# Moving the transposed row maxima from the shared PSUM bank 6 into spare columns of bank 0, and re-placing the waits that guard bank 6

A Trainium2 kernel in raw Bass, reviewed for correctness before it was run.

## The reference

~~~python
import numpy as np
import jax
import jax.numpy as jnp
def _softmax(x, axis=-1):
    return jax.nn.softmax(x, axis=axis)
def _gelu(x):
    return jax.nn.gelu(x, approximate=True)
def _silu(x):
    return jax.nn.silu(x)
def _sigmoid(x):
    return jax.nn.sigmoid(x)
def _layernorm(x, axis=-1, eps=1e-05):
    m = jnp.mean(x, axis=axis, keepdims=True)
    v = jnp.var(x, axis=axis, keepdims=True)
    return (x - m) / jnp.sqrt(v + eps)
def _scatter_add(tgt, idx, src, axis=0):
    return tgt.at[idx].add(src)
def _segment_sum(src, seg, n):
    return jax.ops.segment_sum(src, seg, n)
kernel_name = 'mk_flamingo_gated_d1_seqx_r8_6bb5d5'
def setup_inputs(seed: int=0):
    np.random.seed(seed)
    _w = jnp.asarray
    def _rec_inputs():
        import jax
        import jax.numpy as jnp
        _rk = jax.random.key(seed)
        x = -1.394e-06 + 0.9999 * jax.random.normal(jax.random.fold_in(_rk, 1), (64, 128, 128), jnp.float32)
        _lenS = 128 - jax.random.randint(jax.random.fold_in(_rk, 7), (64,), 0, max(1, 128 // 4) + 1, jnp.int32)
        _lenS2 = 77 - jax.random.randint(jax.random.fold_in(_rk, 8), (64,), 0, max(1, 77 // 4) + 1, jnp.int32)
        _ctx_1024P = jax.random.normal(jax.random.fold_in(_rk, 11), (64, 16, 128), jnp.float32)
        _ctx_1024c = jax.random.dirichlet(jax.random.fold_in(_rk, 511), 0.3 * jnp.ones((16,), jnp.float32), (64, 77))
        _ctx_1024t = jnp.einsum('bsk,bkd->bsd', _ctx_1024c, _ctx_1024P)
        _ctx_1024t = _ctx_1024t * jax.lax.rsqrt(jnp.mean(jnp.square(_ctx_1024t)) + 1e-12) * 0.953939
        ctx_1024 = -0.000292821 + 1.00034 * (_ctx_1024t + 0.3 * jax.random.normal(jax.random.fold_in(_rk, 611), (64, 77, 128), jnp.float32))
        _validS = jnp.arange(128)[None, :] < _lenS[:, None]
        _validS2 = jnp.arange(77)[None, :] < _lenS2[:, None]
        _causal = jnp.tril(jnp.ones((128, 128), dtype=bool))
        mask_1x1xSxS2_ik0 = jnp.where(jnp.broadcast_to(_validS2[0:1, None, None, :], (1, 1, 128, 77)), 0, 1).astype(jnp.int32)
        _g = jax.random.normal(jax.random.fold_in(_rk, 9001), (2, 1), jnp.float32)
        _g = jnp.sign(_g) * jnp.maximum(jnp.abs(_g), 1.0) + (_g == 0) * 1.0
        g_xattn = _g[0]
        g_ffn = _g[1]
        return (x, ctx_1024, mask_1x1xSxS2_ik0, g_xattn, g_ffn)
    x, ctx_1024, mask_1x1xSxS2_ik0, g_xattn, g_ffn = _rec_inputs()
    def _L0_xattn_setup():
        import jax, jax.numpy as jnp
        import numpy as np
        from math import sqrt
        HEADS = 16
        D_MODEL = 128
        HEAD_DIM = D_MODEL // HEADS
        B, SEQ = (2, 256)
        key = jax.random.key(seed)
        ks = jax.random.split(key, 8)
        k = jax.random.normal(ks[0], (B, SEQ, D_MODEL), dtype=jnp.float32)
        q = jax.random.normal(ks[1], (B, SEQ, D_MODEL), dtype=jnp.float32)
        v = jax.random.normal(ks[2], (B, SEQ, D_MODEL), dtype=jnp.float32)
        mask = jnp.tril(jnp.ones((SEQ, SEQ), dtype=jnp.int32))[None, None, :, :]
        s = 1.0 / sqrt(HEAD_DIM)
        Wq = jax.random.normal(ks[3], (HEAD_DIM, HEAD_DIM), dtype=jnp.float32) * s
        Wk = jax.random.normal(ks[4], (HEAD_DIM, HEAD_DIM), dtype=jnp.float32) * s
        Wv = jax.random.normal(ks[5], (HEAD_DIM, HEAD_DIM), dtype=jnp.float32) * s
        Wo = jax.random.normal(ks[6], (D_MODEL, D_MODEL), dtype=jnp.float32) * (1.0 / sqrt(D_MODEL))
        bo = jax.random.normal(ks[7], (D_MODEL,), dtype=jnp.float32) * 0.01
        return {'key': k, 'query': q, 'value': v, 'mask': mask, 'Wq': Wq, 'Wk': Wk, 'Wv': Wv, 'Wo': Wo, 'bo': bo}
    _L0_xattn_all = _L0_xattn_setup()
    _L0_xattn_in = {k: v for k, v in _L0_xattn_all.items() if k in ('Wq', 'Wk', 'Wv', 'Wo', 'bo')}
    del _L0_xattn_all
    def _L0_ffn_setup():
        import jax, jax.numpy as jnp
        import numpy as np
        D_MODEL = 128
        EXPERT_DIM = 256
        N_EXPERTS = 8
        LN_EPS = 1e-05
        def _bit_quant(W):
            scale = jnp.clip(jnp.mean(jnp.abs(W), axis=-1, keepdims=True), 1e-05, None)
            w_q = jnp.clip(jnp.round(W / scale), -1.0, 1.0) * scale
            return W + jax.lax.stop_gradient(w_q - W)
        key = jax.random.key(seed)
        ks = jax.random.split(key, 7)
        x = jax.random.normal(ks[0], (4, 256, D_MODEL), dtype=jnp.float32)
        shared_w1 = jax.random.normal(ks[1], (EXPERT_DIM, D_MODEL), dtype=jnp.float32) / np.sqrt(EXPERT_DIM)
        shared_w2 = jax.random.normal(ks[2], (D_MODEL, EXPERT_DIM), dtype=jnp.float32) / np.sqrt(D_MODEL)
        expert_w1 = jax.random.normal(ks[3], (N_EXPERTS, EXPERT_DIM, D_MODEL), dtype=jnp.float32) / np.sqrt(EXPERT_DIM)
        expert_w2 = jax.random.normal(ks[4], (N_EXPERTS, D_MODEL, EXPERT_DIM), dtype=jnp.float32) / np.sqrt(D_MODEL)
        router_w = 0.02 * jax.random.normal(ks[5], (N_EXPERTS, D_MODEL), dtype=jnp.float32)
        ln_gamma = jnp.ones((D_MODEL,), dtype=jnp.float32)
        ln_beta = jnp.zeros((D_MODEL,), dtype=jnp.float32)
        return {'x': x, 'shared_w1': shared_w1, 'shared_w2': shared_w2, 'expert_w1': expert_w1, 'expert_w2': expert_w2, 'router_w': router_w, 'ln_gamma': ln_gamma, 'ln_beta': ln_beta}
    _L0_ffn_all = _L0_ffn_setup()
    _L0_ffn_in = {k: v for k, v in _L0_ffn_all.items() if k in ('shared_w1', 'shared_w2', 'expert_w1', 'expert_w2', 'router_w', 'ln_gamma', 'ln_beta')}
    del _L0_ffn_all
    return {'x': x, 'ctx_1024': ctx_1024, 'mask_1x1xSxS2_ik0': mask_1x1xSxS2_ik0, 'g_xattn': g_xattn, 'g_ffn': g_ffn, 'L0_xattn_Wq': _L0_xattn_in['Wq'], 'L0_xattn_Wk': _L0_xattn_in['Wk'], 'L0_xattn_Wv': _L0_xattn_in['Wv'], 'L0_xattn_Wo': _L0_xattn_in['Wo'], 'L0_xattn_bo': _L0_xattn_in['bo'], 'L0_ffn_shared_w1': _L0_ffn_in['shared_w1'], 'L0_ffn_shared_w2': _L0_ffn_in['shared_w2'], 'L0_ffn_expert_w1': _L0_ffn_in['expert_w1'], 'L0_ffn_expert_w2': _L0_ffn_in['expert_w2'], 'L0_ffn_router_w': _L0_ffn_in['router_w'], 'L0_ffn_ln_gamma': _L0_ffn_in['ln_gamma'], 'L0_ffn_ln_beta': _L0_ffn_in['ln_beta']}
def reference(x, ctx_1024, mask_1x1xSxS2_ik0, g_xattn, g_ffn, L0_xattn_Wq, L0_xattn_Wk, L0_xattn_Wv, L0_xattn_Wo, L0_xattn_bo, L0_ffn_shared_w1, L0_ffn_shared_w2, L0_ffn_expert_w1, L0_ffn_expert_w2, L0_ffn_router_w, L0_ffn_ln_gamma, L0_ffn_ln_beta):
    import jax
    import jax.numpy as jnp
    def _L0_xattn_ref(key, query, value, mask, Wq, Wk, Wv, Wo, bo):
        import jax, jax.numpy as jnp
        import numpy as np
        from math import sqrt
        HEADS = 16
        D_MODEL = 128
        HEAD_DIM = D_MODEL // HEADS
        B, SEQ = (2, 256)
        b, q_len, d = query.shape
        k_len = key.shape[1]
        hd = d // HEADS
        k = key.reshape(b, k_len, HEADS, hd)
        q = query.reshape(b, q_len, HEADS, hd)
        v = value.reshape(b, k_len, HEADS, hd)
        k = jnp.einsum('bkhd,ed->bkhe', k, Wk)
        q = jnp.einsum('bqhd,ed->bqhe', q, Wq)
        v = jnp.einsum('bvhd,ed->bvhe', v, Wv)
        product = jnp.einsum('bqhd,bkhd->bhqk', q, k)
        product = jnp.where(mask == 0, jnp.float32(-1e+20), product)
        product = product / jnp.float32(sqrt(hd))
        score = jax.nn.softmax(product, axis=-1)
        out = jnp.einsum('bhqv,bvhd->bqhd', score, v).reshape(b, q_len, d)
        out = out @ Wo.T + bo
        return out
    def _L0_ffn_ref(x, shared_w1, shared_w2, expert_w1, expert_w2, router_w, ln_gamma, ln_beta):
        import jax, jax.numpy as jnp
        import numpy as np
        D_MODEL = 128
        EXPERT_DIM = 256
        N_EXPERTS = 8
        LN_EPS = 1e-05
        def _bit_quant(W):
            scale = jnp.clip(jnp.mean(jnp.abs(W), axis=-1, keepdims=True), 1e-05, None)
            w_q = jnp.clip(jnp.round(W / scale), -1.0, 1.0) * scale
            return W + jax.lax.stop_gradient(w_q - W)
        mu = jnp.mean(x, axis=-1, keepdims=True)
        var = jnp.mean(jnp.square(x - mu), axis=-1, keepdims=True)
        h = (x - mu) / jnp.sqrt(var + LN_EPS) * ln_gamma + ln_beta
        sw1, sw2 = (_bit_quant(shared_w1), _bit_quant(shared_w2))
        shared_out = jax.nn.silu(jnp.einsum('btd,fd->btf', h, sw1)) @ sw2.T
        probs = jax.nn.softmax(h @ router_w.T, axis=-1)
        top_prob = jnp.max(probs, axis=-1)
        top_idx = jnp.argmax(probs, axis=-1)
        ew1, ew2 = (_bit_quant(expert_w1), _bit_quant(expert_w2))
        h1 = jax.nn.silu(jnp.einsum('btd,efd->ebtf', h, ew1))
        eo = jnp.einsum('ebtf,edf->ebtd', h1, ew2)
        gate = jax.nn.one_hot(top_idx, N_EXPERTS, dtype=h.dtype) * top_prob[..., None]
        routed_out = jnp.einsum('ebtd,bte->btd', eo, gate)
        return shared_out + routed_out
    x = x + jnp.tanh(g_xattn[0]) * _L0_xattn_ref(ctx_1024, _layernorm(x, axis=-1), ctx_1024, mask_1x1xSxS2_ik0, L0_xattn_Wq, L0_xattn_Wk, L0_xattn_Wv, L0_xattn_Wo, L0_xattn_bo)
    x = x + jnp.tanh(g_ffn[0]) * _L0_ffn_ref(_layernorm(x, axis=-1), L0_ffn_shared_w1, L0_ffn_shared_w2, L0_ffn_expert_w1, L0_ffn_expert_w2, L0_ffn_router_w, L0_ffn_ln_gamma, L0_ffn_ln_beta)
    return x
_drawn_inputs = setup_inputs
def setup_inputs(seed=0):
    import zlib
    import numpy as np
    out = dict(_drawn_inputs(seed))
    spreads = {'L0_ffn_ln_gamma': (1.0, 0.2), 'L0_ffn_ln_beta': (0.0, 0.362)}
    factors = {'L0_xattn_bo': 7.789}
    for name, (base, spread) in spreads.items():
        noise = np.random.default_rng([zlib.crc32(name.encode()), seed]).standard_normal(out[name].shape)
        drawn = base * np.exp(spread * noise) if base else spread * noise
        out[name] = jnp.asarray(drawn.astype(out[name].dtype))
    for name, factor in factors.items():
        out[name] = (out[name] * factor).astype(out[name].dtype)
    return out
~~~

## The kernel before

This version passed the check below.

Parts that the change does not touch are left out, as marked.

~~~python
import numpy as np
import concourse.bass as bass
from concourse import mybir
from contextlib import ExitStack
FP32 = mybir.dt.float32
BF16 = mybir.dt.bfloat16
I32 = mybir.dt.int32
FP32R = mybir.dt.float32r
ALU = mybir.AluOpType
ACT = mybir.ActivationFunctionType
AX = mybir.AxisListType
P = 128
B, SQ, D = 64, 128, 128
SK = 77
H = 16
HD = D // H
GH = 4
G = H // GH
GR = P // G
GK = GH * SK
SP = SK + 1
CH = 3
CR = GH * SP // CH
PIECES = 6
QB = 4
NQ = B // QB
XC = 8
E, F = 8, 256
FB = F // P
NE = E + 1
EPS = 1e-5
TOKENS = B * SQ
REGION = TOKENS + P
ROW = D + 4
NT = -(-(TOKENS // P + E - 1) // 12) * 12
LG = 384
PARTS = 3
MR = P - SK
PAYS = 4
SLOTS = 6
NG = NT // 2 // SLOTS
MASKED = -1e20
BANK = 512
def ge(eng, sem, value):
    if not isinstance(value, int) or value > 0:
        eng.wait_ge(sem, value)
def build(nc, A):
    ctx = ExitStack()
    with ctx:
        def sb(name, shape, dt=FP32):
            return ctx.enter_context(nc.sbuf_tensor(name, shape, dt))
        def sem(name):
            return ctx.enter_context(nc.semaphore(name))
        PS = ctx.enter_context(nc.psum_tensor("PS", [P, 8, BANK], FP32))
        X = sb("X", [P, B, D])
        ctxq = sb("ctxq", [CR, 2, QB, CH, D])
        own = sb("own", [CR, CH, GR])
        ident = sb("ident", [P, P])
        identb = sb("identb", [P, P], BF16)
        ones = sb("ones", [P, P])
        headsel = sb("headsel", [P, H, HD])
        rowsel = sb("rowsel", [P, GH])
        pairsel = sb("pairsel", [P, G, GH, SP], BF16)
        mask_i = sb("mask_i", [P, SK], I32)
        maskneg = sb("maskneg", [P, GH, SK], BF16)
        maskpad = sb("maskpad", [P, P], BF16)
        seen = sb("seen", [P, 1])
        moving = sb("moving", [P, P], BF16)
        wq8 = sb("wq8", [P, HD])
        wk8 = sb("wk8", [P, HD])
        wv8 = sb("wv8", [P, HD])
        wq_bd = sb("wq_bd", [P, H, HD])
        wk_bd = sb("wk_bd", [P, H, HD])
        wv_bd = sb("wv_bd", [P, H, HD])
        wo_sb = sb("wo_sb", [P, D])
        woT = sb("woT", [P, D])
        MT = sb("MT", [P, P])
        WVO = sb("WVO", [P, D])
        gx = sb("gx", [P, 1])
        gf = sb("gf", [P, 1])
        tgx = sb("tgx", [P, 1])
        tgf = sb("tgf", [P, 1])
        bo = sb("bo", [P, D])
        gamma = sb("gamma", [P, 1])
        beta = sb("beta", [P, 1])
        w1n = sb("w1n", [P, NE, FB, D])
        w2n = sb("w2n", [P, NE, F])
        wabs = sb("wabs", [P, NE, FB])
        half = sb("half", [P, NE, FB])
        nhalf = sb("nhalf", [P, NE, FB])
        wabs2 = sb("wabs2", [P, NE])
        half2 = sb("half2", [P, NE])
        nhalf2 = sb("nhalf2", [P, NE])
        rw = sb("rw", [E, D])
        carrier = sb("carrier", [P, 1])
        act_carrier = sb("act_carrier", [P, 1])
        RWT = sb("RWT", [P, E])
        st = sb("st", [P, B, 6])
        mv = sb("mv", [P, B, 2])
        ve = sb("ve", [P, B])
        sd = sb("sd", [P, B])
        rstd = sb("rstd", [P, B])
        nmr = sb("nmr", [P, B])
# ... lines 104 to 115 left out
        nm_rest = sb("nm_rest", [P, H])
        nm3 = sb("nm3", [P, PARTS * H], BF16)
        shared = sb("shared", [P, 2 * G * CH * P])
        PT = shared[0:CR, :].rearrange("p (s g c) -> p s g c", s=2, g=G)
# ... lines 120 to 190 left out
        split_step, nm_split = sem("split_step"), sem("nm_split")
        nmT_psum, moving_ready = sem("nmT_psum"), sem("moving_ready")
        shifted, exp_done = sem("shifted"), sem("exp_done")
        pv_done, o_ready, proj_done, x1_done = sem("pv_done"), sem("o_ready"), sem("proj_done"), sem("x1_done")
# ... lines 195 to 208 left out
        N_W = 8
        FIRST = B // XC
        @block.sync
        def _(sp):
# ... lines 213 to 216 left out
            def load_ctx(q, s):
                ge(sp, vm_ready, QB * (q - 1))
                for i in range(GH):
                    row, end = i * SP, i * SP + SK
# ... lines 221 to 227 left out
            def load_ctxp(q):
                ge(sp, ctxT_psum, q)
                sp.dma_start(ctxp[:], A["ctx"][q * QB:(q + 1) * QB].rearrange("b k d -> k b d")).then_inc(ctxp_in, 16)
            load_x(0)
# ... lines 232 to 257 left out
            def group(g, first=False):
                for k in range(SLOTS):
                    if not first:
                        sp.wait_ge(out_done[k], 32 * g)
                    for a in range(2):
                        row = sp.value_load(tile_row[0:1, bass.ds((g * SLOTS + k) * 2 + a, 1)], min_val=0, max_val=E * REGION)
                        sp.dma_start(tin[:, k, a, :], A["rows"][bass.ds(row, P), :]).then_inc(tile_in[k], 16)
            group(0, True)
            with sp.Fori(0, NG - 1) as gi:
                group(gi + 1)
# ... lines 268 to 270 left out
        def _(pool):
# ... lines 272 to 286 left out
            step(nc.gpsimd.memset(onesb[:], 1.0))
            step(nc.gpsimd.tensor_copy(identb[:], ident[:]))
            step(nc.gpsimd.memset(maskpad[:], 0.0))
            pool.sem_inc(masks_early, 1)
# ... lines 291 to 302 left out
            def expand_keys(b):
                q, j = b // QB, b % QB
                pool.wait_ge(kp_copied, q + 1)
                ge(pool, shifted, 2 * (b - 2 * QB) + 2)
                nc.gpsimd.tensor_tensor(kbd[:, q % 2, j, :, 0:SK], kp[:, j].unsqueeze(1).broadcast_to([P, GH, SK]),
                                        rowsel[:].unsqueeze(2).broadcast_to([P, GH, SK]), ALU.mult).then_inc(kbd_ready, 1)
# ... lines 309 to 312 left out
            step(nc.gpsimd.affine_select(out=pairs, in_=pairs, compare_op=ALU.not_equal, fill=1.0,
                                         base=-MR, pattern=[[0, H], [-1, SK]], channel_multiplier=1))
            for part_ in range(PARTS):
                step(nc.gpsimd.affine_select(out=pairs, in_=pairs, compare_op=ALU.not_equal, fill=1.0,
                                             base=-part_ * H, pattern=[[-1, H], [0, SK]], channel_multiplier=1))
# ... lines 318 to 333 left out
            def make_vm(b):
                q, j = b // QB, b % QB
                if j == 0:
                    pool.wait_ge(ctx_in[q % 2], 16 * PIECES * (q // 2 + 1))
                ge(pool, pv_done, b - 1)
                nc.gpsimd.tensor_tensor(two_heads(vm[:, b % 2], P, GR), two_heads(ctxq[:, q % 2, j], D, GR),
                                        two_heads(own[:], GR, 0), ALU.mult).then_inc(vm_ready, 1)
            def split_max(b):
                pool.wait_ge(max_ready, 2 * b + 2)
                ge(pool, nmT_psum, b)
                nc.gpsimd.tensor_copy(nm3[:, 0:H], nm[:, b % 2]).then_inc(split_step, 1)
                pool.wait_ge(split_step, 3 * b + 1)
                nc.gpsimd.tensor_tensor(nm_rest[:], nm[:, b % 2], nm3[:, 0:H], ALU.subtract).then_inc(split_step, 1)
                pool.wait_ge(split_step, 3 * b + 2)
                nc.gpsimd.tensor_copy(nm3[:, H:2 * H], nm_rest[:]).then_inc(split_step, 1)
                pool.wait_ge(split_step, 3 * b + 3)
                nc.gpsimd.tensor_tensor(nm3[:, 2 * H:3 * H], nm_rest[:], nm3[:, H:2 * H], ALU.subtract).then_inc(nm_split, 1)
            def root(q, part_):
                of = slice(q * QB, (q + 1) * QB)
# ... lines 353 to 409 left out
        def _(dve):
# ... lines 411 to 476 left out
            def take_max(b, u):
                dve.wait_ge(scores_ready, 2 * b + u + 1)
                ge(dve, nm_split, b - 1)
                nc.vector.tensor_reduce(nm[:, b % 2, 2 * u * GH:2 * (u + 1) * GH].rearrange("p (g i) -> p g i", g=2),
                                        PS[:, 0:2, 0:GK].rearrange("p g (i k) -> p g i k", k=SK),
                                        AX.X, ALU.max, negate=True).then_inc(max_ready, 1)
            def normalise(b):
                dve.wait_ge(pv_done, b + 1)
                nc.vector.reciprocal(rinv[:], PS[:, 7, P:2 * P]).then_inc(rinv_done, 1)
                dve.wait_ge(rinv_done, b + 1)
                ge(dve, proj_done, b)
                nc.vector.tensor_tensor(oT[:], PS[:, 7, 0:P], rinv[:], ALU.mult).then_inc(o_ready, 1)
            def residual(b):
# ... lines 490 to 584 left out
            dve.wait_ge(ffw_in, 16 * 4)
            step(nc.vector.tensor_reduce(wabs[:], w1n[:], AX.X, ALU.add, apply_absolute_value=True))
            step(nc.vector.tensor_reduce(wabs2[:], w2n[:], AX.X, ALU.add, apply_absolute_value=True))
            step(nc.vector.tensor_scalar(wabs[:], wabs[:], 1.0 / D, 1e-5, ALU.mult, ALU.max))
            step(nc.vector.tensor_scalar(wabs2[:], wabs2[:], 1.0 / F, 1e-5, ALU.mult, ALU.max))
# ... lines 590 to 607 left out
            def normalise_tile(g, k):
                n = g * SLOTS + k
                dve.wait_ge(tile_in[k], 32 * (g + 1))
                ge(dve, tileT_psum, n - 1)
                for a in range(2):
                    ins = nc.vector.tensor_scalar(xh[:, k % 2, a], tin[:, k, a, 0:D], tin[:, k, a, D:D + 1],
                                                  tin[:, k, a, D + 1:D + 2], ALU.mult, ALU.add)
                ins.then_inc(xh_ready, 1)
            def split(g, k):
                n = g * SLOTS + k
                s = k % 2
                dve.wait_ge(tileT_copied, n + 1)
                ge(dve, zr_psum, n - 1)
                for part_, (src, to) in enumerate(((hT[:, s], rest[:]), (rest[:], hpart[:, s, 2]))):
                    nc.vector.tensor_copy(hpart[:, s, part_], src).then_inc(h_part, 1)
# ... lines 623 to 641 left out
            def group(g, first=False, last=False):
                for k in range(SLOTS):
# ... lines 644 to 649 left out
                    elif not last:
                        split(g + 1, 0)
                    if k > 0:
                        combine(g, k - 1)
                    elif not first:
                        combine(g - 1, SLOTS - 1)
            group(0, first=True)
            with dve.Fori(0, NG - 2) as gi:
                group(gi + 1)
            group(NG - 1, last=True)
            combine(NG - 1, SLOTS - 1)
        @block.scalar
        def _(act):
            for t, name, arrived in ((wq8, "Wq", qk_in), (wk8, "Wk", qk_in), (wv8, "Wv", w_in)):
                w = A[name]
                act.dma_start(t[:], bass.AP(w.tensor, w.offset, [[0, H], [HD, HD], [1, HD]])).then_inc(arrived, 16)
                if name == "Wk":
                    act.dma_start(mask_i[:], A["mask"][0, 0]).then_inc(qk_in, 16)
            act.dma_start(wo_sb[:], A["Wo"][:, :]).then_inc(w_in, 16)
            act.dma_start(gx[:], A["g_x"].unsqueeze(0).broadcast_to([P, 1])).then_inc(w_in, 16)
            act.dma_start(gf[:], A["g_f"].unsqueeze(0).broadcast_to([P, 1])).then_inc(w_in, 16)
            act.dma_start(bo[:], A["bo"].unsqueeze(0).broadcast_to([P, D])).then_inc(w_in, 16)
            act.dma_start(gamma[:], A["gamma"].unsqueeze(1)).then_inc(w_in, 16)
            act.dma_start(beta[:], A["beta"].unsqueeze(1)).then_inc(w_in, 16)
            act.dma_start(rw[:], A["rw"][:, :]).then_inc(w_in, 16)
            def roots_of(of, nth):
                act.wait_ge(var_ready, nth)
                nc.scalar.activation(sd[:, of], ve[:, of], ACT.Sqrt).then_inc(sd_ready, 1)
            roots_of(slice(0, FIRST), 1)
            def normalised(to, b):
                return nc.scalar.activation(to[:, b % QB, :], X[:, b, :], ACT.Identity, bias=nmr[:, b:b + 1], scale=rstd[:, b:b + 1])
            def make_xn(q, pair):
                if q == 2:
                    act.wait_ge(stats_ready, 2)
                if pair == 0:
                    ge(act, xT_psum, q)
                normalised(xn, QB * q + 2 * pair)
                ins = normalised(xn, QB * q + 2 * pair + 1)
                if pair == 1:
                    ins.then_inc(xn_ready, 1)
            def make_h(q, pair):
                if pair == 0:
                    act.wait_ge(root_step, 10 * q + 10)
                    ge(act, hT_psum, q)
                normalised(hx, QB * q + 2 * pair)
                ins = normalised(hx, QB * q + 2 * pair + 1)
                if pair == 1:
                    ins.then_inc(h_ready, 1)
            def copy_h(q):
                act.wait_ge(hT_psum, q + 1)
                nc.scalar.activation(hq[:], PS[:, 6, :], ACT.Identity,
                                     bias=beta[:], scale=gamma[:]).then_inc(hT_copied, 1)
            def copy_xT(q):
                act.wait_ge(xT_psum, q + 1)
                ge(act, shifted, 2 * QB * (q - 1))
                nc.scalar.copy(xT[:, q % 2], PS[:, 6, :]).then_inc(xT_copied, 1)
            def copy_ctxT(q):
                act.wait_ge(ctxT_psum, q + 1)
                nc.scalar.copy(ctxT[:], PS[:, 6, 0:QB * SK]).then_inc(ctxT_copied, 1)
            def copy_kp(q):
                act.wait_ge(kp_psum, q + 1)
                ge(act, kbd_ready, QB * q)
                nc.scalar.copy(kp[:].rearrange("p j k -> p (j k)"), PS[:, 6, 0:QB * SK]).then_inc(kp_copied, 1)
            def copy_max(b):
                act.wait_ge(nmT_psum, b + 1)
                ge(act, shifted, 2 * b)
                nc.scalar.copy(moving[0:PARTS * H, :], PS[0:PARTS * H, 6, 0:P]).then_inc(moving_ready, 1)
            def exps(b, u):
                act.wait_ge(shifted, 2 * b + 2 - u)
                ge(act, pv_done, b - 1)
                nc.scalar.activation(PT[:, b % 2, 2 * u:2 * u + 2, :], PS[0:CR, 2 + 2 * u:4 + 2 * u, 0:CH * P], ACT.Exp,
                                     scale=float(1.0 / np.sqrt(HD))).then_inc(exp_done, 1)
            copy_ctxT(0)
            copy_kp(0)
            act.wait_ge(stats_ready, 1)
            make_xn(0, 0)
            make_xn(0, 1)
            act.wait_ge(maskT_psum, 1)
            nc.scalar.copy(moving[:], PS[:, 5, 0:P]).then_inc(maskT_copied, 1)
            act.wait_ge(maskT_copied, 1)
            copy_xT(0)
            act.wait_ge(w_in, 16 * N_W)
            nc.scalar.activation(tgx[:], gx[:], ACT.Tanh)
            nc.scalar.activation(tgf[:], gf[:], ACT.Tanh).then_inc(tanh_ready, 1)
            nc.scalar.copy(act_carrier[:], gx[:]).then_inc(act_carried, 1)
            copy_ctxT(1)
            make_xn(1, 0)
            for t in range(B + 2):
                q, j = t // QB, t % QB
                if t >= 2:
                    exps(t - 2, 0)
                if 1 <= t < B + 1:
                    copy_max(t - 1)
                if j == 0 and q + 1 < NQ:
                    copy_kp(q + 1)
                if j == 1 and q + 1 < NQ:
                    copy_xT(q + 1)
                if j == 2 and q + 2 < NQ:
                    copy_ctxT(q + 2)
                if j == 3 and 2 <= q < NQ:
                    copy_h(q - 2)
                if 1 <= t < B + 1:
                    exps(t - 1, 1)
                if t == 3:
                    roots_of(slice(FIRST, B), 2)
                if t == 4:
                    make_xn(2, 0)
                if j == 0 and q + 1 < NQ:
                    make_xn(q + 1, 1)
                if t > 3 and j == 3 and q + 2 < NQ:
                    make_xn(q + 2, 0)
                if j in (1, 2) and 2 <= q < NQ:
                    make_h(q - 2, j - 1)
            for q in (NQ - 2, NQ - 1):
                make_h(q, 0)
                make_h(q, 1)
                copy_h(q)
            def fill_pay(q, s):
                quad_ = slice(q * QB, (q + 1) * QB) if isinstance(q, int) else bass.ds(q * QB, QB)
                nc.scalar.copy(pay[:, s, :, 0:D], X[:, quad_, :])
                for col, t in ((0, rstd), (1, nmr), (2, topp)):
                    nc.scalar.copy(pay[:, s, :, D + col:D + col + 1], t[:, quad_].unsqueeze(2))
                nc.scalar.copy(pay[:, s, :, D + 3:ROW].bitcast(I32), tok_i[:, quad_].unsqueeze(2))
                nc.scalar.copy(pay_i[:, s], pos_i[:, quad_]).then_inc(pay_ready, 1)
            def exp_logits(part_):
                half_ = slice(part_ * B // 2, (part_ + 1) * B // 2)
                act.wait_ge(top_ready, part_ + 1)
                nc.scalar.activation(gate[:, half_], lg[:, half_], ACT.Exp).then_inc(gexp_ready, 1)
            exp_logits(0)
            act.wait_ge(pos_ready, 1)
            act.wait_ge(root_step, 10 * NQ)
            for s in range(PAYS):
                fill_pay(s, s)
# ... lines 783 to 787 left out
            with act.Fori(0, NQ // PAYS - 2) as i4:
                for s in range(PAYS):
                    act.wait_ge(sorted_out[s], 16 * QB * (i4 + 2))
                    act.wait_ge(act_carried, PAYS * i4 + s + 1)
                    nc.scalar.copy(act_carrier[:], gx[:]).then_inc(act_carried, 1)
                    fill_pay(PAYS * (i4 + 2) + s, s)
            def copy_tileT(g, k):
                n = g * SLOTS + k
                act.wait_ge(tileT_psum, n + 1)
                ge(act, split_done, n - 1)
                nc.scalar.activation(hT[:, k % 2], PS[:, 6, 0:2 * P], ACT.Identity,
                                     bias=beta[:], scale=gamma[:]).then_inc(tileT_copied, 1)
            def silus(g, k, experts):
                n = g * SLOTS + k
                s = k % 2
                act.wait_ge(zs_psum, n + 1)
                ge(act, y_psum, n - 1)
                for f in range(FB):
                    if f == 1:
                        act.wait_ge(zr_psum, n + 1)
                    nc.scalar.activation(h1s[:, s, f], PS[:, s, f * 2 * P:(f + 1) * 2 * P], ACT.Silu, scale=wabs[:, E, f:f + 1])
                for a in range(2):
                    for f in range(FB):
                        ins = nc.scalar.activation(h1r[:, s, a, f], PS[:, 2 + s, (2 * a + f) * P:(2 * a + f + 1) * P], ACT.Silu,
                                                   scale=wabs[:, bass.ds(experts[a], 1), f:f + 1].squeeze(1))
                ins.then_inc(silu_done, 1)
            act.wait_ge(tables_ready, 1)
            act.wait_ge(wT_copied, NE)
            copy_tileT(0, 0)
            def group(g, last=False):
                experts = nc.values_load_multi_w_load_instructions(
                    tile_e[0:1, bass.ds(2 * SLOTS * g, 2 * SLOTS)], engines=[mybir.EngineType.Activation], min_val=0, max_val=E - 1,
                    skip_runtime_bounds_check_because="tile_e is a count of 0 or more, kept to E - 1 by a minimum")[1]
                for k in range(SLOTS):
                    if k < SLOTS - 1:
                        copy_tileT(g, k + 1)
                    elif not last:
                        copy_tileT(g + 1, 0)
                    silus(g, k, experts[2 * k:2 * k + 2])
            group(0)
            with act.Fori(0, NG - 2) as gi:
                group(gi + 1)
            group(NG - 1, last=True)
        @block.tensor
        def _(pe):
            def keep_busy(n):
                for _ in range(n):
                    nc.tensor.matmul(PS[:, 3, :], onesb[:], onesb[:].unsqueeze(1).broadcast_to([P, BANK // P, P]),
                                     start=True, stop=True)
            pe.wait_ge(masks_early, 1)
            keep_busy(6)
            pe.wait_ge(qk_ready, 1)
            nc.tensor.matmul(PS[:, 1, 0:P], wk_bd[:].rearrange("p h d -> p (h d)"),
                             wq_bd[:].rearrange("p h d -> p (h d)"), start=True, stop=True).then_inc(MT_psum, 1)
            def transpose_x(q):
                pe.wait_ge(xn_ready, q + 1)
                for j in range(QB):
                    ins = nc.tensor.transpose(PS[:, 6, j * P:(j + 1) * P], xn[:, j, :], ident[:])
                ins.then_inc(xT_psum, 1)
            def transpose_ctx(q):
                pe.wait_ge(ctxp_in, 16 * (q + 1))
                for j in range(QB):
                    ins = nc.tensor.transpose(PS[:, 6, j * SK:(j + 1) * SK], ctxp[:, j, :], ident[0:SK, 0:SK])
                ins.then_inc(ctxT_psum, 1)
            def project_keys(q):
                pe.wait_ge(ctxT_copied, q + 1)
                nc.tensor.matmul(PS[:, 6, 0:QB * SK], MT[:], ctxT[:], start=True, stop=True).then_inc(kp_psum, 1)
            def put_mask(b, u):
                ge(pe, max_ready, 2 * b + u)
                for v in range(2):
                    nc.tensor.matmul(PS[:, v, 0:GK], identb[:], maskneg[:].rearrange("p i k -> p (i k)"),
                                     start=True, stop=False)
            def scores(b, u):
                q, j = b // QB, b % QB
                if u == 0:
                    if j == 0:
                        pe.wait_ge(xT_copied, q + 1)
                    pe.wait_ge(kbd_ready, b + 1)
                for v in range(2):
                    g = 2 * u + v
                    r = slice(g * GR, (g + 1) * GR)
                    ins = nc.tensor.matmul(PS[:, v, 0:GK].rearrange("p (i k) -> p i k", k=SK), xT[r, q % 2, j * P:(j + 1) * P],
                                           kbd[r, q % 2, j, :, 0:SK], start=False, stop=True, tile_position=(g * GR, 0))
                ins.then_inc(scores_ready, 1)
            def transpose_max(b):
                pe.wait_ge(nm_split, b + 1)
                misc_free(b)
                nc.tensor.matmul(PS[0:PARTS * H, 6, 0:P], nm3[:], identb[:], start=True, stop=True).then_inc(nmT_psum, 1)
            def scores_of_pairs(b, u):
                q, j = b // QB, b % QB
                ge(pe, exp_done, 2 * b - u)
                for c in range(CH):
                    for g in (2 * u, 2 * u + 1):
                        r = slice(g * GR, (g + 1) * GR)
                        nc.tensor.matmul(PS[0:CR, 2 + g, c * P:(c + 1) * P],
                                         kbd[r, q % 2, j].rearrange("p i k -> p (i k)")[:, c * CR:(c + 1) * CR],
                                         xT[r, q % 2, j * P:(j + 1) * P], start=c == 0, stop=False,
                                         tile_position=(g * GR, 0), skip_group_check=True)
            def shift(b, u):
                pe.wait_ge(moving_ready, b + 1)
                if b == 0:
                    pe.wait_ge(pairs_ready, 1)
                    pe.wait_ge(maskT_copied, 1)
                for g in (2 * u, 2 * u + 1):
                    for c in range(CH):
                        ins = nc.tensor.matmul(PS[0:CR, 2 + g, c * P:(c + 1) * P],
                                               pairsel[:, g].rearrange("p i k -> p (i k)")[:, c * CR:(c + 1) * CR],
                                               moving[:], start=False, stop=c == CH - 1, skip_group_check=True)
                ins.then_inc(shifted, 1)
            def weigh(b):
                pe.wait_ge(exp_done, 2 * b + 2)
                ge(pe, o_ready, b)
                ge(pe, x1_done, b)
                for w, col in ((own[:], P), (vm[:, b % 2], 0)):
                    if col == 0:
                        pe.wait_ge(vm_ready, b + 1)
                    for c in range(CH):
                        for g in range(G):
                            ins = nc.tensor.matmul(PS[g * GR:(g + 1) * GR, 7, col:col + P], w[:, c, :] if col else w[:, c, g, :],
                                                   PT[:, b % 2, g, c * P:(c + 1) * P], start=c == 0, stop=c == CH - 1,
                                                   tile_position=(0, g * GR))
                ins.then_inc(pv_done, 1)
            def project(b, logits_of=None):
                pe.wait_ge(o_ready, b + 1)
                ge(pe, x1_done, b)
                if b == 0:
                    pe.wait_ge(bo_ready, 1)
                nc.tensor.matmul(PS[:, 7, 2 * P:2 * P + D], oT[:], WVO[:], start=True, stop=False)
                ins = nc.tensor.matmul(PS[:, 7, 2 * P:2 * P + D], onesb[:], bo3[:], start=False, stop=True)
                if logits_of is not None:
                    ins = logits()
                ins.then_inc(proj_done, 1)
            def transpose_h(q):
                pe.wait_ge(h_ready, q + 1)
                for j in range(QB):
                    ins = nc.tensor.transpose(PS[:, 6, j * P:(j + 1) * P], hx[:, j, :], ident[:])
                ins.then_inc(hT_psum, 1)
            def logits(slot=0):
                for j in range(QB):
                    ins = nc.tensor.matmul(PS[:, 7, LG + (slot * QB + j) * E:LG + (slot * QB + j + 1) * E],
                                           hq[:, j * P:(j + 1) * P], RWT[:], start=True, stop=True)
                return ins
            def misc_free(b):
                q, j = b // QB, b % QB
                if j == 0 and q + 1 < NQ:
                    pe.wait_ge(kp_copied, q + 2)
                if j == 1 and q + 1 < NQ:
                    pe.wait_ge(xT_copied, q + 2)
                if j == 2 and q + 2 < NQ:
                    pe.wait_ge(ctxT_copied, q + 3)
                if j == 3 and q >= 2:
                    pe.wait_ge(hT_copied, q - 1)
            def misc(b):
                q, j = b // QB, b % QB
                ge(pe, moving_ready, b)
                if j == 0 and q + 1 < NQ:
                    project_keys(q + 1)
                if j == 1 and q + 1 < NQ:
                    transpose_x(q + 1)
                if j == 2 and q + 2 < NQ:
                    transpose_ctx(q + 2)
                if j == 3 and q >= 2:
                    transpose_h(q - 2)
            pe.wait_ge(maskpad_ready, 1)
            nc.tensor.matmul(PS[:, 5, 0:P], maskpad[:], identb[:], start=True, stop=True).then_inc(maskT_psum, 1)
            transpose_ctx(0)
            pe.wait_ge(MT_copied, 1)
            project_keys(0)
            keep_busy(6)
            pe.wait_ge(kp_copied, 1)
            transpose_x(0)
            keep_busy(4)
            pe.wait_ge(bd_ready, 1)
            nc.tensor.transpose(PS[:, 0, 0:P], wo_sb[:], ident[:]).then_inc(wo_psum, 1)
            pe.wait_ge(wo_copied, 1)
            nc.tensor.matmul(PS[:, 0, 0:P], wv_bd[:].rearrange("p h d -> p (h d)"), woT[:],
                             start=True, stop=True).then_inc(wvo_psum, 1)
            nc.tensor.transpose(PS[:, 4, 0:E], rw[:], ident[0:E, 0:E]).then_inc(rw_psum, 1)
            pe.wait_ge(rw_copied, 1)
            pe.wait_ge(xT_copied, 1)
            transpose_ctx(1)
            keep_busy(2)
            pe.wait_ge(ctxT_copied, 2)
            for t in range(B + 3):
                if t < B:
                    put_mask(t, 0)
                    scores(t, 0)
                if 1 <= t < B + 1:
                    scores_of_pairs(t - 1, 1)
                    transpose_max(t - 1)
                if t >= 3:
                    project(t - 3, t // QB - 3 if t % QB == 2 and 3 <= t // QB < NQ else None)
                if t < B:
                    misc(t)
                    put_mask(t, 1)
                if 1 <= t < B + 1:
                    shift(t - 1, 1)
                if t < B:
                    scores(t, 1)
                if 1 <= t < B + 1:
                    scores_of_pairs(t - 1, 0)
                if 2 <= t < B + 2:
                    weigh(t - 2)
                if 1 <= t < B + 1:
                    shift(t - 1, 0)
            pe.wait_ge(x1_done, B)
            logits(0)
            for q, slot in ((NQ - 2, 1), (NQ - 1, 2)):
                transpose_h(q)
                pe.wait_ge(hT_copied, q + 1)
                ins = logits(slot)
            ins.then_inc(logits_done, 1)
            for part_ in range(2):
                half_ = eqb[:, part_ * B // 2:(part_ + 1) * B // 2].rearrange("p b e -> p (b e)")
                pe.wait_ge(eq_ready, part_ + 1)
                nc.tensor.matmul(PS[:, 2 * part_, 0:B // 2 * E], trib[:], half_, start=True, stop=True)
                nc.tensor.matmul(PS[:, 2 * part_ + 1, 0:B // 2 * E], onesb[:], half_, start=True, stop=True).then_inc(ranks_psum, 1)
            pe.wait_ge(quantised, 1)
            for e in range(NE):
                if e >= 2:
                    pe.wait_ge(wT_copied, e - 1)
                for f in range(FB):
                    nc.tensor.transpose(PS[:, 2 * (e % 2), f * P:(f + 1) * P], w1n[:, e, f, :], ident[:])
                for f in range(FB):
                    ins = nc.tensor.transpose(PS[:, 2 * (e % 2) + 1, f * P:(f + 1) * P],
                                              w2n[:, e, f * P:(f + 1) * P], ident[:])
                ins.then_inc(wT_psum, 1)
            def load_experts(first_tile, n):
                return nc.values_load_multi_w_load_instructions(
                    tile_e[0:1, bass.ds(first_tile, n)], engines=[mybir.EngineType.PE], min_val=0, max_val=E - 1,
                    skip_runtime_bounds_check_because="tile_e is a count of 0 or more, kept to E - 1 by a minimum")[1]
            def transpose_tile(g, k):
                n = g * SLOTS + k
                pe.wait_ge(xh_ready, n + 1)
                ge(pe, tileT_copied, n)
                for a in range(2):
                    ins = nc.tensor.transpose(PS[:, 6, a * P:(a + 1) * P], xh[:, k % 2, a], ident[:])
                ins.then_inc(tileT_psum, 1)
            def first_layer(g, k, experts):
                n = g * SLOTS + k
                s = k % 2
                pe.wait_ge(split_done, n + 1)
                ge(pe, silu_done, n - 1)
                for f in range(FB):
                    for h in range(3):
                        ins = nc.tensor.matmul(PS[:, s, f * 2 * P:(f + 1) * 2 * P], W1T[:, E, f, :], hpart[:, s, h],
                                               start=h == 0, stop=h == 2)
                ins.then_inc(zs_psum, 1)
                for a in range(2):
                    e = experts[a]
                    for f in range(FB):
                        for h in range(3):
                            ins = nc.tensor.matmul(PS[:, 2 + s, (2 * a + f) * P:(2 * a + f + 1) * P],
                                                   W1T[:, bass.ds(e, 1), f, :].squeeze(1), hpart[:, s, h, a * P:(a + 1) * P],
                                                   start=h == 0, stop=h == 2)
                ins.then_inc(zr_psum, 1)
            def second_layer(g, k, experts):
                n = g * SLOTS + k
                s = k % 2
                pe.wait_ge(silu_done, n + 1)
                ge(pe, res_ready, n - 1)
                for a in range(2):
                    for f in range(FB):
                        nc.tensor.matmul(PS[:, 4 + s, 2 * a * P:(2 * a + 1) * P], h1s[:, s, f, a * P:(a + 1) * P],
                                         W2T[:, E, f, :], start=f == 0, stop=f == FB - 1)
                    e = experts[a]
                    for f in range(FB):
                        ins = nc.tensor.matmul(PS[:, 4 + s, (2 * a + 1) * P:(2 * a + 2) * P], h1r[:, s, a, f],
                                               W2T[:, bass.ds(e, 1), f, :].squeeze(1), start=f == 0, stop=f == FB - 1)
                ins.then_inc(y_psum, 1)
            pe.wait_ge(tables_ready, 1)
            pe.wait_ge(wT_copied, NE)
            transpose_tile(0, 0)
            def group(g, first=False, last=False):
# ... lines 1062 to 1074 left out
                return experts[2 * SLOTS - 2:]
            group(0, first=True)
            with pe.Fori(0, NG - 2) as gi:
                group(gi + 1)
            second_layer(NG - 1, SLOTS - 1, group(NG - 1, last=True))
NAMES = {"x": "x", "ctx": "ctx_1024", "mask": "mask_1x1xSxS2_ik0", "g_x": "g_xattn", "g_f": "g_ffn",
         "Wq": "L0_xattn_Wq", "Wk": "L0_xattn_Wk", "Wv": "L0_xattn_Wv", "Wo": "L0_xattn_Wo", "bo": "L0_xattn_bo",
         "sw1": "L0_ffn_shared_w1", "sw2": "L0_ffn_shared_w2", "ew1": "L0_ffn_expert_w1",
         "ew2": "L0_ffn_expert_w2", "rw": "L0_ffn_router_w", "gamma": "L0_ffn_ln_gamma", "beta": "L0_ffn_ln_beta"}
def kernel(**inputs):
# ... lines 1085 to 1088 left out
    for short, name in NAMES.items():
        a = np.ascontiguousarray(inputs[name])
        arrays[f"in_{short}"] = a
        args[short] = nc.dram_tensor(f"in_{short}", a.shape, mybir.dt.from_np(a.dtype), kind="ExternalInput").ap()
    args["out"] = nc.dram_tensor("out", (B, SQ, D), FP32, kind="ExternalOutput").ap()
    args["rows"] = nc.dram_tensor("rows", (E * REGION + P, ROW), FP32, kind="Internal").ap()
# ... lines 1095 to 1098 left out
~~~

## The change

The change separates the transposed row maxima from the rotating miscellaneous work in PSUM bank 6. Each score bank uses only 308 of its 512 columns, so the 48 x 128 transpose goes to bank 0 at columns 384 to 511. Bank 6 then serves only key projections and transposes, and `misc(b)` waits only for the previous bank 6 copy through `misc_free(b - 1)`. TensorE no longer waits for ScalarE's `copy_max` before miscellaneous work, and the maxima no longer wait for the bank 6 copies.

~~~diff
--- before.py
+++ after.py
@@ -33,8 +33,9 @@
 REGION = TOKENS + P
 ROW = D + 4
 NT = -(-(TOKENS // P + E - 1) // 12) * 12
 LG = 384
+NM = 384
 PARTS = 3
 MR = P - SK
 PAYS = 4
 SLOTS = 6
@@ -712,9 +713,9 @@
                 nc.scalar.copy(kp[:].rearrange("p j k -> p (j k)"), PS[:, 6, 0:QB * SK]).then_inc(kp_copied, 1)
             def copy_max(b):
                 act.wait_ge(nmT_psum, b + 1)
                 ge(act, shifted, 2 * b)
-                nc.scalar.copy(moving[0:PARTS * H, :], PS[0:PARTS * H, 6, 0:P]).then_inc(moving_ready, 1)
+                nc.scalar.copy(moving[0:PARTS * H, :], PS[0:PARTS * H, 0, NM:NM + P]).then_inc(moving_ready, 1)
             def exps(b, u):
                 act.wait_ge(shifted, 2 * b + 2 - u)
                 ge(act, pv_done, b - 1)
                 nc.scalar.activation(PT[:, b % 2, 2 * u:2 * u + 2, :], PS[0:CR, 2 + 2 * u:4 + 2 * u, 0:CH * P], ACT.Exp,
@@ -870,10 +871,9 @@
                                            kbd[r, q % 2, j, :, 0:SK], start=False, stop=True, tile_position=(g * GR, 0))
                 ins.then_inc(scores_ready, 1)
             def transpose_max(b):
                 pe.wait_ge(nm_split, b + 1)
-                misc_free(b)
-                nc.tensor.matmul(PS[0:PARTS * H, 6, 0:P], nm3[:], identb[:], start=True, stop=True).then_inc(nmT_psum, 1)
+                nc.tensor.matmul(PS[0:PARTS * H, 0, NM:NM + P], nm3[:], identb[:], start=True, stop=True).then_inc(nmT_psum, 1)
             def scores_of_pairs(b, u):
                 q, j = b // QB, b % QB
                 ge(pe, exp_done, 2 * b - u)
                 for c in range(CH):
@@ -938,9 +938,10 @@
                 if j == 3 and q >= 2:
                     pe.wait_ge(hT_copied, q - 1)
             def misc(b):
                 q, j = b // QB, b % QB
-                ge(pe, moving_ready, b)
+                if b > 0:
+                    misc_free(b - 1)
                 if j == 0 and q + 1 < NQ:
                     project_keys(q + 1)
                 if j == 1 and q + 1 < NQ:
                     transpose_x(q + 1)
@@ -990,8 +991,9 @@
                     weigh(t - 2)
                 if 1 <= t < B + 1:
                     shift(t - 1, 0)
             pe.wait_ge(x1_done, B)
+            misc_free(B - 1)
             logits(0)
             for q, slot in ((NQ - 2, 1), (NQ - 1, 2)):
                 transpose_h(q)
                 pe.wait_ge(hT_copied, q + 1)
~~~

## The check

The check is the build for the chip, then a run in the instruction-level simulator with its race detector on. The run must end, and the outputs must be finite and agree with the reference within bounds. The ways it can end:

A. it passes
B. a data race: two accesses to the same memory (SBUF, PSUM or DRAM) that nothing orders, a PSUM bank conflict among them
C. a semaphore race: a wait that different increments can meet, or an increment or clear that is not ordered with a wait and can change what the wait sees
D. deadlock or hang: instructions wait on each other for ever, whether the build finds the cycle, the simulator stops, or the run times out
E. NaN or inf turns up in an output or on the way
F. wrong values: finite, but they differ from the reference by more than the check allows
G. a read of memory that was never written or still holds another tile's data, or an access out of bounds
H. the build refuses the kernel: no space, an operand or instruction that the hardware rules do not allow, or a check of the builder such as low-precision accumulation
I. the chip stops the program with an error

## The review, before the run

**Bank 6, the relieved bank.** Before, `transpose_max(b)` called `misc_free(b)`, and `misc` waited for `moving_ready`. Now `misc(t)` calls `misc_free(t - 1)`, so the ACT copy of trip t-1's result is awaited before bank 6 is rewritten.
- t=0 is covered by `pe.wait_ge(ctxT_copied, 2)` before the loop.
- `misc_free(B - 1)` waits for `hT_copied` >= 14 (q=15), which `copy_h(13)` supplies, before `transpose_h(14)`. Safe.

**Deadlock.** ACT's copies of trip t-1 need only PE work of trip t-1 and earlier, so the new wait closes no cycle.

**Columns and bytes.** GK = 4 * 77 = 308 and NM = 384, so the maxima use 384..511. That fits the bank and overlaps no score column. The 48 partitions match `moving[0:PARTS * H, :]`.

**Accumulation bits.** `transpose_max` has `start=True` and clears the bits of bank 0 in quadrants 0 and 1.
- On PE, `put_mask(t,0)` and `scores(t,0)` close their group first, and `put_mask(t,1)` opens the next one later. No group is open in between.
- Cleared bits do not alter the data. Values are safe.

**Reuse of the maxima columns.** `transpose_max(b+1)` follows `shift(b, 1)` on PE, which waits for `moving_ready` b+1. `copy_max(b)` has read its columns by then. `moving` itself is still guarded by `ge(act, shifted, 2 * b)`.

**Bank 0 across engines, the least trusted place.** Bank 0 now has a second writer and a second reader that the old waits do not cover. The Trainium skill's PSUM page says two engines may not touch the same bank and 32-partition quadrant at once, even in disjoint columns, and counts two reads as a collision.

1. PE write against DVE read.
   - In trip t, `scores(t, 0)` raises `scores_ready` to 2t+1. That releases `take_max(t, 0)`, which reads `PS[:, 0:2, 0:GK]`. Its other wait is `nm_split` >= t-1, already old.
   - PE goes on through the six matmuls of `scores_of_pairs(t-1, 1)` to `transpose_max(t-1)`, which writes bank 0. Its only wait is `nm_split` >= t.
   - `split_max(t-1)` supplies that after `max_ready` >= 2t, meaning `take_max(t-1, 1)`. Nothing waits for `max_ready` 2t+1.
   - For t=1, `take_max(1,0)` and `transpose_max(0)` are unordered.
   - The reduce covers 616 elements per partition, about 0.64 µs at one per cycle plus a fixed cost. Overlap is therefore likely in time as well.

2. ACT read against PE write.
   - `copy_max(t-1)` reads `PS[0:48, 0, 384:512]` after `nmT_psum` >= t.
   - PE's next bank 0 write is `put_mask(t, 1)`, which waits only for `max_ready` >= 2t+1.
   - The deleted `ge(pe, moving_ready, b)` in `misc` sat between the two and would have ordered them. The remaining `moving_ready` wait is in `shift(t-1, 1)`, after `put_mask(t, 1)`.

3. ACT read against DVE read. `copy_max(t-1)` and `take_max(t, 0)` both read bank 0 with no order between them.

Each pair shares quadrants 0 and 1 of bank 0, so quadrants do not separate them.

**What the rest of the kernel does.** Elsewhere the visible code keeps banks exclusive. `weigh(b)` waits for `x1_done` b, although it writes columns 0..255 of bank 7 and the projection sits at 256..383. That wait makes sense only if the whole bank is the unit of protection. No similar wait was added for bank 0.

**Remaining points.** `nm3` reuse is still guarded by `nmT_psum`. Semaphore totals are unchanged, dtypes are as before, and the build sees a legal 128-column output inside one bank. If bank sharing were ignored, the numbers would be right.

Chances: A 9%, B 84%, C 1%, D 2%, E 0.5%, F 1%, G 1%, H 1%, I 0.5%.

Forecast: B

## The result

The version failed with a data race.

~~~text
PsumBankConflict: PSUM bank conflict (core 0): DVE READ(PS) and the earlier PE WRITE(PS) both use PSUM bank 0, partitions 0-31, and nothing orders them: the earlier instruction is PE instruction #56 and engine DVE is only synchronized with PE instructions through #49. Two engines may not access one 2048-byte PSUM bank within the same 32-partition quadrant at the same time, reads included and whether or not their bytes overlap (here partitions 0-47 on PE and 0-127 on DVE): the bank is one single-ported RAM per partition and the hardware does not arbitrate. On trn2 the NEFF runs to completion and NRT reports TRAINIUM_NC_ERROR_TYPE_PSUM_COLLISION (NRT_EXEC_COMPLETED_WITH_ERR, code 1004), a colliding read can return corrupted data and a colliding Activation or DVE write is mostly dropped; measured for every pairing of a PE write, an Activation read or write and a DVE read or write in one block, clean across quadrants and across banks. Order the two with a semaphore wait, or put them on different banks. (neuron-cc's scheduler fences such pairs, in a pass concourse does not run; Tile serializes the accesses to each PSUM bank.)
Prior Instruction I-6228 :  PE Matmult wait:S[nm_split]>=1 out=[dt.float32@PS_set+384:[[4096, 48], [1, 128]]] in=[dt.bfloat16@identb_set:[[128, 128], [1, 128]], dt.bfloat16@nm3_set:[[48, 128], [1, 48]]] start_tensor_calc=True stop_tensor_calc=True tile_size=(128, 64) tile_position=(0, 0)  update:S[nmT_psum]++1
Current Instruction I-2434 : DVE TensorReduce wait:S[scores_ready]>=3 out=[dt.float32@nm_set+16:[[32, 128], [1, 8]]] in=[dt.float32@PS_set:[[4096, 128], [512, 2], [77, 4], [1, 77]]] op=AluOpType.max axis=AxisListType.X negate=True  update:S[max_ready]++1
~~~

## The repair

A later version passed the same check. Against the failing version:

~~~diff
--- before.py
+++ after.py
@@ -28,19 +28,18 @@
 E, F = 8, 256
 FB = F // P
 NE = E + 1
 EPS = 1e-5
 TOKENS = B * SQ
 REGION = TOKENS + P
 ROW = D + 4
 NT = -(-(TOKENS // P + E - 1) // 12) * 12
 LG = 384
-NM = 384
 PARTS = 3
 MR = P - SK
 PAYS = 4
 SLOTS = 6
 NG = NT // 2 // SLOTS
 MASKED = -1e20
 BANK = 512
 def ge(eng, sem, value):
     if not isinstance(value, int) or value > 0:
@@ -708,19 +707,19 @@
                 act.wait_ge(ctxT_psum, q + 1)
                 nc.scalar.copy(ctxT[:], PS[:, 6, 0:QB * SK]).then_inc(ctxT_copied, 1)
             def copy_kp(q):
                 act.wait_ge(kp_psum, q + 1)
                 ge(act, kbd_ready, QB * q)
                 nc.scalar.copy(kp[:].rearrange("p j k -> p (j k)"), PS[:, 6, 0:QB * SK]).then_inc(kp_copied, 1)
             def copy_max(b):
                 act.wait_ge(nmT_psum, b + 1)
                 ge(act, shifted, 2 * b)
-                nc.scalar.copy(moving[0:PARTS * H, :], PS[0:PARTS * H, 0, NM:NM + P]).then_inc(moving_ready, 1)
+                nc.scalar.copy(moving[0:PARTS * H, :], PS[0:PARTS * H, 2, 0:P]).then_inc(moving_ready, 1)
             def exps(b, u):
                 act.wait_ge(shifted, 2 * b + 2 - u)
                 ge(act, pv_done, b - 1)
                 nc.scalar.activation(PT[:, b % 2, 2 * u:2 * u + 2, :], PS[0:CR, 2 + 2 * u:4 + 2 * u, 0:CH * P], ACT.Exp,
                                      scale=float(1.0 / np.sqrt(HD))).then_inc(exp_done, 1)
             copy_ctxT(0)
             copy_kp(0)
             act.wait_ge(stats_ready, 1)
             make_xn(0, 0)
@@ -866,19 +865,20 @@
                     pe.wait_ge(kbd_ready, b + 1)
                 for v in range(2):
                     g = 2 * u + v
                     r = slice(g * GR, (g + 1) * GR)
                     ins = nc.tensor.matmul(PS[:, v, 0:GK].rearrange("p (i k) -> p i k", k=SK), xT[r, q % 2, j * P:(j + 1) * P],
                                            kbd[r, q % 2, j, :, 0:SK], start=False, stop=True, tile_position=(g * GR, 0))
                 ins.then_inc(scores_ready, 1)
             def transpose_max(b):
                 pe.wait_ge(nm_split, b + 1)
-                nc.tensor.matmul(PS[0:PARTS * H, 0, NM:NM + P], nm3[:], identb[:], start=True, stop=True).then_inc(nmT_psum, 1)
+                ge(pe, exp_done, 2 * b)
+                nc.tensor.matmul(PS[0:PARTS * H, 2, 0:P], nm3[:], identb[:], start=True, stop=True).then_inc(nmT_psum, 1)
             def scores_of_pairs(b, u):
                 q, j = b // QB, b % QB
                 ge(pe, exp_done, 2 * b - u)
                 for c in range(CH):
                     for g in (2 * u, 2 * u + 1):
                         r = slice(g * GR, (g + 1) * GR)
                         nc.tensor.matmul(PS[0:CR, 2 + g, c * P:(c + 1) * P],
                                          kbd[r, q % 2, j].rearrange("p i k -> p (i k)")[:, c * CR:(c + 1) * CR],
                                          xT[r, q % 2, j * P:(j + 1) * P], start=c == 0, stop=False,
~~~

## Which parts matter

Each of these was run through the same check:

- only the part of the repair at lines 717 to 717 (from `nc.scalar.copy(moving[0:PARTS * H, :], PS[0:PARTS * H, 0, NM:NM + P]).`) of the failing version: read memory that it had not written, or went out of bounds ("RuntimeError: Attempt to read data for psum tensor PS (id: 1) accessed memory that's uninitialized")
- only the part of the repair at lines 875 to 875 (from `nc.tensor.matmul(PS[0:PARTS * H, 0, NM:NM + P], nm3[:], identb[:], sta`) of the failing version: read memory that it had not written, or went out of bounds ("RuntimeError: Attempt to read data for psum tensor PS (id: 1) accessed memory that's uninitialized")
- the repair without its part at lines 37 to 37 (from `NM = 384`) of the failing version: passed the check

## Why

**Cause.** Two changed lines give bank 0 a second kind of traffic. `transpose_max` now writes `PS[0:PARTS * H, 0, NM:NM + P]`, and `copy_max` now reads it. Columns 384..511 do not overlap the scores in 0..307, but they lie in the same 2 KiB bank, and partitions 0..47 cover quadrants 0 and 1. `take_max` reads that bank from DVE on all partitions. In bank 6 the transposed maxima met no DVE read in the code shown of this loop.

**The instructions in the message.** The DVE instruction waits `scores_ready>=3` and writes `nm_set+16`. With `2 * b + u + 1` = 3 and `b % 2` = 1, it is `take_max(1, 0)`. The PE instruction waits `nm_split>=1`, so it is `transpose_max(0)`. Both belong to trip t=1.

**The numbers #49 and #56.** They follow by counting PE matmuls and transposes:
- Before the loop: 6 + 1 (MT) + 1 (mask) + 4 + 1 + 6 + 4 + 4 + 3 (wo, WVO, rw) + 4 + 2 = 36.
- Trip t=0: `put_mask` 2, `scores` 2, `project_keys(1)` 1, `put_mask` 2, `scores` 2, giving 45.
- Trip t=1: `put_mask` 2, then `scores(1, 0)` 2. The last of these is #49 and raises `scores_ready` to 3.
- `scores_of_pairs(0, 1)` issues 3 * 2 = 6, up to #55. `transpose_max(0)` is #56.

**Why nothing orders them.**
- `take_max(1, 0)` is released by #49. Its other wait, `ge(dve, nm_split, b - 1)`, has value 0 and is not emitted, so DVE knows nothing of #56.
- In the other direction, PE would have to wait for `max_ready` >= 3 before #56. It waits only for `nm_split` >= 1, which rests on `max_ready` >= 2. The wait for 3 is in `put_mask(1, 1)`, later in PE's order.

The run met the write first and then the read.

**The repair.** It moves both ends to `PS[0:PARTS * H, 2, 0:P]` and adds `ge(pe, exp_done, 2 * b)`. In the code shown, the attention loop touches bank 2 only from PE and ACT, so the DVE read is out of the way.
- Before the write: the last reader of bank 2 is `exps(b - 1, 0)`. ACT's order makes it increment number 2b of `exp_done`, which is what the added wait names.
- After the write: `scores_of_pairs(b, 0)` is the next writer. It comes after `shift(b, 1)`, whose `pe.wait_ge(moving_ready, b + 1)` means `copy_max(b)` has read.

This is a cure: the bank gets a free interval bounded by waits on both sides.

**Which parts count.** The write and the read must move together. Either alone reads columns that nothing had written: bank 2 before its first scores, or bank 0 from column 384. Removing `NM = 384` is tidying, since the repair passed without it. The `misc_free` calls of the change stand in the passing version, so they are not the fault.

**Not settled.** The added wait shares a part with the moved matmul, so no run tests it alone. By the code, without it `transpose_max(b)` could overwrite bank 2 while `exps(b - 1, 0)` still needs it (not run). The message stops at the first conflict. By the code, `copy_max(t-1)` against `put_mask(t, 1)`, and `copy_max(t-1)` against `take_max(t, 0)`, were unordered in bank 0 too. Neither was reported.

## On a chip

It would do harm on a chip when the two accesses are in bank 0 at the same time. The Trainium skill's page "PSUM — Partial Sum Buffer" reports that a TensorE write against a VectorE read of one bank and quadrant raises PSUM_COLLISION (status 1004) even at disjoint columns, and that a colliding read mostly returns wrong data, here the row maxima. Whether this pair overlaps in a given run is a matter of timing that nothing shown measures.

## The review in hindsight

The review was right, and it named the reported pair: "For t=1, `take_max(1,0)` and `transpose_max(0)` are unordered." The deciding step was to list what each side waits for. `scores_ready` 3 is raised before the transpose, and the transpose needs only `max_ready` 2 by way of `nm_split`; "Nothing waits for `max_ready` 2t+1" before it. Treating the bank and quadrant as the unit, rather than the columns, made that missing wait a fault.

One claim goes beyond the evidence. "Overlap is therefore likely in time as well" rests on the length of the reduce alone; neither the code nor the message gives start times, and the run met the write before the read. The forecast did not need it, because the checker objects to a missing order rather than to a measured overlap. The review's second and third pairs follow from the code, but the run ended before it could confirm them.

## What to carry to other kernels

When a PSUM region moves into unused columns of another bank, list every engine that touches that bank in those 32-partition quadrants, reads included, and find the waits that order each two accesses by different engines. Disjoint columns do not prevent a bank conflict. Prefer a bank that has a free interval with no accumulation group open in it, and check for a wait on its last reader before it and a wait on the new reader before the next write. Move the producer and the consumer together: either one alone here read unwritten PSUM.
